# A change to a kernel

A Trainium2 kernel in raw Bass. Each change is traced through the code before it is run; then its result is given, and at the end why.

## The inputs

From the reference program:

~~~python
kernel_name = 'mk_adaln_d1_jaxref_r4_1d2b17'
_drawn_inputs = setup_inputs
def setup_inputs(seed: int=0):
    np.random.seed(seed)
    _w = jnp.asarray
    def _L0_attn_setup():
        import jax, jax.numpy as jnp
        import numpy as np
        HIDDEN = 1024
        HEAD_DIM = 128
        N_Q_HEADS = 32
        N_KV_HEADS = 8
        SLIDING_WINDOW = 256
        ROPE_THETA = 10000.0
        BATCH, SEQ = (1, 512)
        def _rope(t, pos):
            d = t.shape[-1]
            half = d // 2
            inv_freq = ROPE_THETA ** (-jnp.arange(half, dtype=jnp.float32) / half)
            ang = pos[:, None].astype(jnp.float32) * inv_freq[None, :]
            cos = jnp.cos(ang)[None, :, None, :]
            sin = jnp.sin(ang)[None, :, None, :]
            t1, t2 = (t[..., :half], t[..., half:])
            return jnp.concatenate([t1 * cos - t2 * sin, t1 * sin + t2 * cos], axis=-1)
        key = jax.random.key(seed)
        ks = jax.random.split(key, 5)
        w_scale = HIDDEN ** (-0.5)
        return {'x': jax.random.normal(ks[0], (BATCH, SEQ, HIDDEN), jnp.float32), 'wq': jax.random.normal(ks[1], (HIDDEN, N_Q_HEADS * HEAD_DIM), jnp.float32) * w_scale, 'wk': jax.random.normal(ks[2], (HIDDEN, N_KV_HEADS * HEAD_DIM), jnp.float32) * w_scale, 'wv': jax.random.normal(ks[3], (HIDDEN, N_KV_HEADS * HEAD_DIM), jnp.float32) * w_scale, 'wo': jax.random.normal(ks[4], (N_Q_HEADS * HEAD_DIM, HIDDEN), jnp.float32) * w_scale}
    _L0_attn_in = _L0_attn_setup()
    def _L0_ffn_setup():
        import jax, jax.numpy as jnp
        import numpy as np
        N_EXPERTS = 8
        TOP_K = 2
        D_MODEL = 1024
        RANK = 64
        key = jax.random.key(seed)
        k0, k1, k2, k3 = jax.random.split(key, 4)
        inputs = jax.random.normal(k0, (4, 512, D_MODEL), dtype=jnp.float32)
        gate_w = jax.random.normal(k1, (N_EXPERTS, D_MODEL), dtype=jnp.float32) * 0.02
        lora_A = jax.random.normal(k2, (N_EXPERTS, RANK, D_MODEL), dtype=jnp.float32) * 0.02
        lora_B = jax.random.normal(k3, (N_EXPERTS, D_MODEL, RANK), dtype=jnp.float32) * 0.02
        return {'inputs': inputs, 'gate_w': gate_w, 'lora_A': lora_A, 'lora_B': lora_B}
    _L0_ffn_in = _L0_ffn_setup()
    _L0_c = _w((lambda *s: np.random.randn(*s).astype(np.float32) * 0.05)(4, 1024))
    _L0_wmod = _w((lambda *s: np.random.randn(*s).astype(np.float32) * 0.05)(1024, 6 * 1024) * 1024 ** (-0.5))
    _d = {'L0_attn_x': _L0_attn_in['x'], 'L0_attn_wq': _L0_attn_in['wq'], 'L0_attn_wk': _L0_attn_in['wk'], 'L0_attn_wv': _L0_attn_in['wv'], 'L0_attn_wo': _L0_attn_in['wo'], 'L0_ffn_gate_w': _L0_ffn_in['gate_w'], 'L0_ffn_lora_A': _L0_ffn_in['lora_A'], 'L0_ffn_lora_B': _L0_ffn_in['lora_B'], 'L0_c': _L0_c, 'L0_wmod': _L0_wmod}
    _x0 = _d['L0_attn_x']
    _d['L0_attn_x'] = jax.random.normal(jax.random.fold_in(jax.random.key(seed), 1), (4, 512, 1024), dtype=_x0.dtype)
    del _x0
    return _d
def setup_inputs(seed=0):
    import zlib
    import numpy as np
    out = dict(_drawn_inputs(seed))
    spreads = {}
    factors = {'L0_ffn_gate_w': 3.524, 'L0_ffn_lora_A': 3.049, 'L0_ffn_lora_B': 3.055}
    for name, (base, spread) in spreads.items():
        noise = np.random.default_rng([zlib.crc32(name.encode()), seed]).standard_normal(out[name].shape)
        drawn = base * np.exp(spread * noise) if base else spread * noise
        out[name] = jnp.asarray(drawn.astype(out[name].dtype))
    for name, factor in factors.items():
        out[name] = (out[name] * factor).astype(out[name].dtype)
    return out
~~~

## The kernel

This version passes the check below. Parts that the changes do not touch are left out, as marked.

~~~python
from contextlib import ExitStack
import numpy as np
import concourse.bass as bass
from concourse import mybir
F32 = mybir.dt.float32
F32R = mybir.dt.float32r
U32 = mybir.dt.uint32
ALU = mybir.AluOpType
ACT = mybir.ActivationFunctionType
P = 128
BATCH, SEQ, D = 4, 512, 1024
HEADS, KV = 32, 8
GQ = HEADS // KV
# ... lines 14 to 50 left out
        "iota": np.tile(np.arange(E, dtype=np.float32), (P, 1)),
    }
def adaln_block(nc, x, wq, wk, wv, wo, gate_wT, lora_aT, lora_bT, c, wmod, cos, sin, mask, ident, iota, out):
    x_rows = x.rearrange("b s d -> (b s) d")
    out_rows = out.rearrange("b s d -> (b s) d")
    mod_d = nc.dram_tensor("mod_scratch", (6 * BATCH, D), F32, kind="Internal").ap()
    x1_d = nc.dram_tensor("x1_scratch", (BATCH * SEQ, D), F32, kind="Internal").ap()
    w_d = {kind: [nc.dram_tensor(f"w_{kind}_{z}_scratch", (KV * P, cols), F32, kind="Internal").ap() for z in ("hi", "lo")]
           for kind, cols in (("v", KT * HD), ("k", KT * HD), ("q", KT * GQ * HD), ("o", GQ * D))}
    hT_d = [nc.dram_tensor(f"hT_{z}_scratch", (BATCH * P, KT, SEQ), F32, kind="Internal").ap() for z in ("hi", "lo")]
    with ExitStack() as top:
        def sb(stack, name, shape, dt=F32):
            return stack.enter_context(nc.sbuf_tensor(name, shape, dt))
        def sem(name):
            return top.enter_context(nc.semaphore(name))
        bank = [top.enter_context(nc.psum_tensor(f"bank{i}", [P, 512], F32)) for i in range(8)]
        ident_t = sb(top, "ident_t", [P, P])
        modT = [sb(top, f"modT{l}", [P, BATCH, 2, KT]) for l in range(2)]
        cT = sb(top, "cT", [P, KT, 32])
        modcur = sb(top, "modcur", [P, 1, 2, KT])
        st2 = sb(top, "st2", [P, QT, 2, 6])
        mv2 = sb(top, "mv2", [P, BATCH, QT, 2])
        lnv2 = sb(top, "lnv2", [P, 6, BATCH * QT])
        mvb = sb(top, "mvb", [P, QT, 2])
        STATS2 = 4 * QT + 1
        s_id = sem("s_id")
        def plain(ins):
            return ins.wait_op(s_id, 16, "sem-ge")
        s_wm = [sem(f"s_wm{i}") for i in range(4)]
        s_c0 = sem("s_c0"); s_sig = sem("s_sig"); s_sil = sem("s_sil"); s_ct = sem("s_ct"); s_ctc = sem("s_ctc")
        s_mm0 = sem("s_mm0"); s_mr0 = sem("s_mr0"); s_mt0 = sem("s_mt0"); s_mod0 = sem("s_mod0")
        s_wp = [sem(f"s_wp{i}") for i in range(4)]
        s_mm1 = sem("s_mm1"); s_mr1 = sem("s_mr1"); s_mt1 = sem("s_mt1"); s_mod1 = sem("s_mod1")
        s_gt = sem("s_gt"); s_gs = sem("s_gs"); s_md = [sem("s_md0"), sem("s_md1")]
        LNB = [5, 6, 3, 4, 7]
        LATE = (2, 5, 3, 4)
        LATE_BANK = [7, 5, 5, 5]
# ... lines 88 to 93 stand in the diff
            eng.dma_start(acc[:, i % 4, :], late_source(i)).then_inc(s_wp[i % 4], 16)
        def p0_sp(eng):
            eng.dma_start(c_in[:], c.rearrange("b (k p) -> (b k) p", p=P)).then_inc(s_c0, 16)
            eng.dma_start(ident_t[:], ident).then_inc(s_id, 16)
            load_chunk(eng, 0, 5, 0)
            for k in range(KT):
                if k >= 4:
                    eng.wait_ge(s_mm0, k - 3)
                eng.dma_start(wm[k % 4][:], wmod[k * P:(k + 1) * P, 0:2 * D]).then_inc(s_wm[k % 4], 16)
                if k == 3:
                    for t, src in ((cos_t, cos), (sin_t, sin), (mask_t, mask)):
# ... lines 105 to 120 stand in the diff
            first_chunk(eng, False)
            act_ln_sqrt(eng, 0)
            for j in (0, 1, 2):
                act_chunk(eng, 0, j)
            eng.wait_ge(s_mm0, KT)
            eng.activation(swapped[0][:], bank[2][:], ACT.Copy).then_inc(s_mr0, 1)
            for k in range(KT):
                act_ln_chunk(eng, 0, k, LNB[k % 5])
                if k in (3, 5):
                    act_chunk(eng, 0, 3 if k == 3 else 4)
# ... lines 131 to 142 stand in the diff
                              row[32 * j:32 * j + BATCH, :]).then_inc(s_md[q], 16)
        def dve_late_gate(eng, q, row, mabs, msgn):
            raw = bank[LATE_BANK[q]][:, 0:256]
            eng.wait_ge(s_mm1, KT * (q + 1))
            v = 5 * q
            eng.tensor_scalar(mabs, raw, -1.0, None, ALU.mult).then_inc(s_gt, 1)
            eng.tensor_scalar(msgn, raw, 0.0, 2.0, ALU.is_ge, ALU.mult).then_inc(s_gt, 1)
            eng.wait_ge(s_gt, v + 2)
            eng.tensor_tensor(mabs, mabs, raw, ALU.max).then_inc(s_gt, 1)
            eng.tensor_scalar(msgn, msgn, -1.0, None, ALU.add).then_inc(s_gt, 1)
            eng.wait_ge(s_gt, v + 4)
            eng.tensor_scalar(mabs, mabs, 0.25, None, ALU.max).then_inc(s_gt, 1)
            eng.wait_ge(s_gt, v + 5)
            eng.tensor_tensor(row, msgn, mabs, ALU.mult).then_inc(s_gs, 1)
        def dve_late_columns(eng, q):
            s = LATE[q] % 3
            eng.wait_ge(s_mt1, q - 1)
            src = bank[6][:, 0:256].rearrange("p (c j q) -> p j c q", c=2, j=4)
            for j in range(4):
                dst = modT[1][:, :, s, 2 * j:2 * j + 2].rearrange("p b c -> p c b")
                eng.tensor_scalar(dst, src[:, j, :, 0:BATCH], float(s), None, ALU.add).then_inc(s_mod1, 1)
        def p0_dve(eng):
            eng.memset(cT[:], 0.0).then_inc(s_sil, 1)
            eng.wait_ge(s_sig, 1)
            eng.tensor_scalar(c_sig[:], c_sig[:], 1.0, None, ALU.add).then_inc(s_sil, 1)
            eng.wait_ge(s_sil, 2)
            eng.reciprocal(c_sig[:], c_sig[:]).then_inc(s_sil, 1)
            eng.wait_ge(s_sil, 3)
            eng.tensor_tensor(c_in[:], c_in[:], c_sig[:], ALU.mult).then_inc(s_sil, 1)
            eng.wait_ge(s_ct, 1)
            eng.tensor_copy(cT[:, :, 0:BATCH], bank[1][:, 0:KT * BATCH].rearrange("p (b k) -> p k b", b=BATCH)).then_inc(s_ctc, 1)
            dve_ln_stats(eng, 0, 1, lambda t: None)
            dve_ln_normalise(eng, 0)
            eng.wait_ge(s_mt0, 1)
            src = bank[1][:].rearrange("p (c j q) -> p j c q", c=4, j=4)
            for s in range(2):
                for j in range(2):
                    dst = modT[0][:, :, s, 4 * j:4 * j + 4].rearrange("p b c -> p c b")
                    eng.tensor_scalar(dst, src[:, 2 * s + j, :, 0:BATCH], float(s), None, ALU.add).then_inc(s_mod0, 1)
            eng.wait_ge(s_mod0, 4)
            dve_ln_mod(eng, 0)
            for k in range(KT):
                dve_ln_chunk(eng, 0, k)
# ... lines 186 to 192 stand in the diff
                dve_mask(eng, 0, u)
            for u in range(EARLY):
                dve_recip(eng, 0, u)
            for u in range(EARLY):
                dve_normalise(eng, 0, u)
        def pe_slice(eng, i, rows):
            q, k = divmod(i, KT)
            for j in range(4):
                m = eng.matmul(bank[LATE_BANK[q]][32 * j:32 * j + 32, 0:256], cT[:, k, :], rows[:, j * 256:(j + 1) * 256],
                               start=k == 0, stop=k == KT - 1)
            m.then_inc(s_mm1, 1)
        def pe_gate_slice(eng, i):
            if i == 0:
                eng.wait_ge(s_h, KT)
            eng.wait_ge(s_wp[i % 4], 16 * (i // 4 + 1))
            pe_slice(eng, i, acc[:, i % 4, :])
        def pe_late_turn(eng, q, row):
            eng.wait_ge(s_mr1, q - 1)
            for cc in range(2):
                m = eng.transpose(bank[6][:, cc * P:(cc + 1) * P], row[:, cc * P:(cc + 1) * P], ident_t[:])
            m.then_inc(s_mt1, 1)
        def p0_pe(eng):
            eng.wait_ge(s_id, 16)
            eng.wait_ge(s_sil, 4)
            eng.transpose(bank[1][:, 0:KT * BATCH], c_in[:], ident_t[0:KT * BATCH, 0:KT * BATCH]).then_inc(s_ct, 1)
            eng.wait_ge(s_ctc, 1)
            for k in range(KT):
                eng.wait_ge(s_wm[k % 4], 16 * (k // 4 + 1))
                for j in range(4):
                    m = eng.matmul(bank[2][32 * j:32 * j + 32, :], cT[:, k, :], wm[k % 4][:, j * 512:(j + 1) * 512],
                                   start=k == 0, stop=k == KT - 1)
                m.then_inc(s_mm0, 1)
            for k in range(5):
                pe_ln_chunk(eng, 0, k, LNB[k], 5)
            eng.wait_ge(s_mr0, 1)
            for cc in range(4):
                m = eng.transpose(bank[1][:, cc * P:(cc + 1) * P], swapped[0][:, cc * P:(cc + 1) * P], ident_t[:])
            m.then_inc(s_mt0, 1)
            eng.wait_ge(s_mod0, 4)
            eng.wait_ge(s_split, 2)
            for k in range(KT):
                eng.wait_ge(s_h, k + 1)
                if k + 5 < KT:
                    pe_ln_chunk(eng, 0, k + 5, LNB[k], 5)
                if k % 2 == 0:
                    eng.wait_ge(s_split, 4 + k // 2)
                mk = mm3(eng, bank[0][:], sl(w_k, lambda t: t[:, k, :]), sl(hT, lambda t: t[:, k, :]), k == 0, k == KT - 1)
                if k == KT - 1:
# ... lines 241 to 251 stand in the diff
                pe_scores(eng, 0, u)
            pe_project(eng, 0, "V", w_v, slice(0, HD), 1, {})
        p1 = ExitStack()
        def sl(pair, f):
            return tuple(f(t) for t in pair)
        def split_pair(stack, name, shape):
            return sb(stack, name + "_hi", shape, F32R), sb(stack, name + "_lo", shape, F32R)
        with ExitStack() as a:
            wm = [sb(a, f"wm{i}", [P, 2 * D]) for i in range(4)]
        w_o = split_pair(p1, "w_o", [P, GQ, D])
        qo = split_pair(p1, "qo", [P, GQ, SEQ])
        kt_ = split_pair(p1, "kt_", [P, SEQ])
        v_ = split_pair(p1, "v_", [P, QT, HD])
        w_q = split_pair(p1, "w_q", [P, KT, GQ * HD])
        w_k = split_pair(p1, "w_k", [P, KT, HD])
        w_v = split_pair(p1, "w_v", [P, KT, HD])
        hT = split_pair(p1, "hT", [P, KT, SEQ])
        acc = sb(p1, "acc", [P, QT, D])
        stage = [sb(p1, f"stage{i}", [P, 1024]) for i in range(2)]
        swapped = [sb(p1, f"swapped{i}", [P, SEQ]) for i in range(2)]
        rotated = [sb(p1, f"rotated{i}", [P, SEQ]) for i in range(2)]
        with ExitStack() as a:
            c_in = sb(a, "c_in", [BATCH * KT, P])
            c_sig = sb(a, "c_sig", [BATCH * KT, P])
            mrow = sb(a, "mrow", [P, 256])
            mabs = sb(a, "mabs", [P, 256])
            msgn = sb(a, "msgn", [P, 256])
        prob = sb(p1, "prob", [P, GQ, 3 * P])
        cos_t = sb(p1, "cos_t", [P, SEQ])
        sin_t = sb(p1, "sin_t", [P, SEQ])
        mask_t = sb(p1, "mask_t", [P, 3 * P])
        nbias = sb(p1, "nbias", [P, UNITS])
        rowsum = sb(p1, "rowsum", [P, UNITS])
        rrow = sb(p1, "rrow", [P, UNITS])
        stats = sb(p1, "stats", [P, QT, 2, 6])
        mv = sb(p1, "mv", [P, QT, 2])
# ... lines 288 to 294 left out
        with ExitStack() as a:
            lx = sb(a, "lx", [P, D])
            lf = sb(a, "lf", [P, KT, P])
            l_hi, l_lo = split_pair(a, "l", [P, KT, P])
        p1.close()
        part_row, part_abs, part_sgn = (lf[:, 2 * i:2 * i + 2, :].rearrange("p k n -> p (k n)") for i in range(3))
        s_cst = sem("s_cst")
        s_stage = [sem("s_stage0"), sem("s_stage1")]
        s_split = sem("s_split")
        s_proj = sem("s_proj")
        s_wo = sem("s_wo")
        s_act = sem("s_act")
        s_dve = sem("s_dve")
        s_swp = sem("s_swp"); s_rs = sem("s_rs"); s_ra = sem("s_ra"); s_rh = sem("s_rh")
        s_qk = sem("s_qk")
        s_vt = sem("s_vt"); s_vh = sem("s_vh"); s_v = sem("s_v")
        s_S = sem("s_S"); s_msk = sem("s_msk"); s_exp = sem("s_exp"); s_rl = sem("s_rl"); s_nrm = [sem(f"s_nrm{h}") for h in range(GQ)]
        s_T = sem("s_T"); s_pth = sem("s_pth"); s_ptl = sem("s_ptl"); s_pv = sem("s_pv"); s_oh = sem("s_oh"); s_ol = sem("s_ol")
        s_xb = [sem(f"s_xb{t}") for t in range(QT)]
        s_ga = sem("s_ga"); s_x1 = sem("s_x1")
        s_ln = sem("s_ln"); s_sq = sem("s_sq"); s_xn = sem("s_xn"); s_lnT = sem("s_lnT"); s_lna = sem("s_lna"); s_lnh = sem("s_lnh"); s_h = sem("s_h")
        s_fin = sem("s_fin"); s_acc0 = sem("s_acc0"); s_mc1 = sem("s_mc1")
        LN_STEPS = 3 * QT + 8
        s_wor = sem("s_wor"); s_st2 = sem("s_st2")
        s_lx = sem("s_lx"); s_lst = sem("s_lst"); s_lsq = sem("s_lsq"); s_lxn = sem("s_lxn"); s_lt = sem("s_lt")
        s_laf = sem("s_laf"); s_lhi = sem("s_lhi"); s_llo = sem("s_llo"); s_hst = sem("s_hst"); s_hl = [sem(f"s_hl{i}") for i in range(KT // 2)]
        TILE_STEPS = 3 + 8
        s_ws = [sem(f"s_ws{j}") for j in range(NC)]
        s_dv = sem("s_dv"); s_dk = sem("s_dk"); s_do = sem("s_do"); s_vk = sem("s_vk"); s_lw = [sem("s_lw0"), sem("s_lw1")]; s_dq = [sem(f"s_dq{c}") for c in range(KT // 2)]
        def bank_free(eng, n, name):
            before = {"Q1": 1, "Q2": 2, "Q3": 3, "V": 4}
            if name in before:
                eng.wait_ge(s_rs, 5 * n + before[name])
        def chunk_source(j, g):
            if j == 0 or j == 5:
                w = wv if j == 0 else wk
                return w[:, bass.ds(g * HD, HD)].rearrange("(k p) n -> p k n", p=P), "p (k n) -> p k n", dict(n=HD)
            if j <= 4:
                k = 2 * (j - 1)
                return wq[k * P:(k + 2) * P, bass.ds(g * GQ * HD, GQ * HD)].rearrange("(k p) n -> p k n", p=P), "p (k n) -> p k n", dict(k=2)
            return wo[bass.ds(g * GQ * HD + (j - 6) * HD, HD), :], None, None
        def load_chunk(eng, slot, j, g):
            src, pat, kw = chunk_source(j, g)
            dst = stage[slot][:]
            if pat:
                dst = dst.rearrange(pat, **kw)
            eng.dma_start(dst, src).then_inc(s_stage[slot], 16)
        def sp_chunk(eng, n, j):
            eng.wait_ge(s_split, 10 * n + j + 1)
            load_chunk(eng, (1 + j) % 2, j, (n + 1) % KV if j == 5 else n % KV)
        def flat(j, z):
            if j in (0, 5):
                return (w_v if j == 0 else w_k)[z][:].bitcast(F32).rearrange("p k n -> p (k n)")
            if j <= 4:
                return w_q[z][:, 2 * (j - 1):2 * j, :].bitcast(F32).rearrange("p k n -> p (k n)")
            return w_o[z][:, j - 6, :].bitcast(F32)
        def kept(j, z, g):
            kind, c = ("v", 0) if j == 0 else ("k", 0) if j == 5 else ("q", j - 1) if j <= 4 else ("o", j - 6)
            return w_d[kind][z][bass.ds(g * P, P), c * 1024:(c + 1) * 1024]
        def sp_keep(eng, j, g):
            for z in range(2):
                eng.dma_start(kept(j, z, g), flat(j, z)).then_inc(s_ws[j], 16)
        def sp_fetch(eng, j, g, landed):
            for z in range(2):
                eng.dma_start(flat(j, z), kept(j, z, g)).then_inc(landed, 16)
        def sp_tile_load(eng, n, rows):
            eng.wait_ge(s_pv, QT * n)
            eng.dma_start(lx[:], rows).then_inc(s_lx, 16)
        def sp_tile_store(eng, b, t):
# ... lines 364 to 370 stand in the diff
            sp_fetch(eng, 0, n % KV, s_dv)
            eng.wait_ge(s_proj, 6 * n + 2)
            sp_fetch(eng, 5, (n + 1) % KV, s_dk)
            if before_o:
# ... lines 375 to 380 stand in the diff
                i = KT * q + k
                c = i - KT
                if c >= 2:
                    eng.wait_ge(s_mm1, i - 1)
                eng.dma_start(stage[c % 2][:], late_source(i)).then_inc(s_lw[c % 2], 16)
        def sp_reload(eng, b1):
            n = b1 * KV
            eng.wait_ge(s_vk, n - 1)
            eng.wait_ge(s_hst, 32 * QT * b1)
            for q in range(KT // 2):
                if q == KT // 4:
                    eng.wait_ge(s_proj, 6 * n + 1)
                for z in range(2):
                    eng.dma_start(hT[z][:, 2 * q:2 * q + 2, :].bitcast(F32), hT_d[z][bass.ds(b1 * P, P), 2 * q:2 * q + 2, :]).then_inc(s_hl[q], 16)
        def sp_groups(eng, b, rows, store):
            for t in range(QT):
                n = b * KV + 1 + t
                sp_direct_group(eng, n, lambda: sp_tile_load(eng, n, rows(t)))
                if store:
                    sp_tile_store(eng, b, t)
            if store:
                with eng.Fori(1 + QT, KV) as g:
                    sp_direct_group(eng, b * KV + g)
            else:
# ... lines 405 to 412 stand in the diff
            last = BATCH - 1
            for j in range(NC - 2):
                eng.wait_ge(s_split, j + 3)
                sp_keep(eng, j, 0 if j != 5 else 1)
            for t in range(QT):
                n = 1 + t
                for j in range(NC):
                    if j == 2:
                        sp_tile_load(eng, n, x_tile(0, t))
                    sp_chunk(eng, n, j)
                    jj, nn = (NC - 2 + j, n - 1) if j < 2 else (j - 2, n)
                    sp_keep(eng, jj, (nn + 1) % KV if jj == 5 else nn)
                sp_tile_store(eng, 0, t)
            with eng.Fori(1 + QT, KV) as n:
                for j in range(NC):
                    sp_chunk(eng, n, j)
                    jj, nn = (NC - 2 + j, n - 1) if j < 2 else (j - 2, n)
                    sp_keep(eng, jj, (nn + 1) % KV if jj == 5 else nn)
            for j in (NC - 2, NC - 1):
                eng.wait_ge(s_split, 10 * (KV - 1) + j + 3)
                sp_keep(eng, j, KV - 1)
            sp_reload(eng, 1)
            for j in range(NC):
                eng.wait_ge(s_ws[j], 32 * KV)
            sp_direct_group(eng, KV)
            with eng.Fori(1, last) as b:
                sp_groups(eng, b, lambda t: x_tile(b, t), True)
                sp_reload(eng, b + 1)
                sp_direct_group(eng, (b + 1) * KV)
            eng.wait_ge(s_x1, 16 * QT + 16)
            sp_groups(eng, last, lambda t: x1_d[t * P:(t + 1) * P, :], False)
        s_hi = sem("s_hi")
        def chunk(j):
            slot = (1 + j) % 2
            if j == 0:
                dst = sl(w_v, lambda w: w[:])
            elif j <= 4:
                dst = sl(w_q, lambda w: w[:, 2 * (j - 1):2 * j, :])
            elif j == 5:
                dst = sl(w_k, lambda w: w[:])
            else:
                dst = sl(w_o, lambda w: w[:, j - 6, :])
            src = stage[slot][:]
            if len(dst[0].shape) == 3:
                src = src.rearrange("p (k n) -> p k n", n=dst[0].shape[2])
            return slot, dst, src
        def act_chunk(eng, n, j):
            slot, dst, src = chunk(j)
            if j == 0:
                eng.wait_ge(s_proj, 6 * n + 1)
            elif j == 5:
                eng.wait_ge(s_proj, 6 * n + 2)
            elif j == 6:
                eng.wait_ge(s_wo, 8 * n + 1)
            if not (isinstance(n, int) and n == 0):
                eng.wait_ge(s_ws[j], 32 * n)
            eng.wait_ge(s_stage[slot], 16 * (5 * n + (1 + j) // 2 + 1))
            eng.activation(dst[0], src, ACT.Copy).then_inc(s_hi, 1)
        def pool_chunk(eng, n, j):
            slot, dst, src = chunk(j)
            eng.wait_ge(s_hi, 10 * n + j + 2)
            eng.tensor_tensor(dst[1], src, dst[0].bitcast(F32), ALU.subtract).then_inc(s_split, 1)
        def first_chunk(eng, pool):
            slot, dst, src = chunk(5)
            if pool:
                eng.wait_ge(s_hi, 1)
                eng.tensor_tensor(dst[1], src, dst[0].bitcast(F32), ALU.subtract).then_inc(s_split, 1)
# ... lines 480 to 488 stand in the diff
                pool_chunk(eng, 0, j)
            eng.wait_ge(s_mm1, KT)
            plain(eng.memset(acc[:], 0.0)).then_inc(s_acc0, 1)
# ... lines 492 to 499 stand in the diff
            with eng.Fori(1, BATCH) as b:
                eng.wait_ge(s_fin, 2 * QT * b)
                plain(eng.memset(acc[:], 0.0)).then_inc(s_acc0, 1)
        def mm3(eng, o, st, mv_, start, stop):
            eng.matmul(o, st[0], mv_[0], start=start, stop=False)
            eng.matmul(o, st[0], mv_[1], start=False, stop=False)
            return eng.matmul(o, st[1], mv_[0], start=False, stop=stop)
        def pe_project(eng, n, name, w, cols, bk, waits, between=lambda k: None):
            bank_free(eng, n, name)
            for k in range(KT):
                if k in waits:
                    eng.wait_ge(*waits[k])
                m = mm3(eng, bank[bk][:], sl(w, lambda t: t[:, k, cols]), sl(hT, lambda t: t[:, k, :]), k == 0, k == KT - 1)
                if k == KT - 1:
                    m.then_inc(s_proj, 1)
                between(k)
        SBANK = [bank[2], bank[3], bank[4]]
        def pe_tile(eng, n, i):
            eng.wait_ge(s_lxn, i + 1)
            eng.wait_ge(s_ptl, UNITS * (n + 1))
            for k in range(KT):
                m = eng.transpose(bank[5 + k // 4][:, (k % 4) * P:(k % 4 + 1) * P], lx[:, k * P:(k + 1) * P], ident_t[:])
            m.then_inc(s_lt, 1)
        def wo_bank(half, fill):
            return bank[1] if fill and half < FILL else SBANK[half % 3]
        def pe_wo(eng, n, half, fill, direct):
            t, c = divmod(half, 2)
            if half == 0:
                if direct:
                    eng.wait_ge(s_do, 128 * (n - (KV - 1)))
                else:
                    eng.wait_ge(s_split, 10 * n + 12)
            if c == 0:
                eng.wait_ge(s_ol, QT * n + t + 1)
            if fill and 1 <= half < FILL:
                eng.wait_ge(s_wor, 8 * n + half + 1)
# ... lines 536 to 573 left out
        def pe_attention(eng, n, k_at, fill, k_direct, b1=None, o_direct=True):
            for u in range(UNITS):
# ... lines 576 to 583 left out
                if u in k_at:
                    k = k_at.index(u)
                    if k == 0:
                        if k_direct:
                            eng.wait_ge(s_dk, 32 * (n - (KV - 1)))
                        else:
                            eng.wait_ge(s_split, 10 * n + 8)
# ... lines 591 to 608 left out
        def pe_qv(eng, n, direct, tile=None, part=None):
            for h in range(GQ):
                def between(k):
                    if part is not None and h < 3 and k % 4 == 3:
                        pe_part_slice(eng, KT * part + 2 + 2 * h + k // 4)
                    if part in (2, 3) and h == 3 and k == 5:
                        pe_late_turn(eng, part, part_row)
# ... lines 616 to 618 left out
                if h == 0:
                    waits = {2 * q: (s_dq[q], 32 * (n - (KV - 1))) if direct else (s_split, 10 * n + 4 + q) for q in range(4)}
# ... lines 621 to 634 left out
        def pe_ln_chunk(eng, b1, k, bk, depth=2):
# ... lines 636 to 666 left out
        def pe_groups(eng, b, ln):
# ... lines 668 to 675 left out
            if not ln:
                for g in range(1 + QT, KV):
# ... lines 678 to 684 left out
                    pe_qv(eng, n, True, part=q)
# ... lines 686 to 693 left out
        def act_rope(eng, n, r, split, early=True):
# ... lines 695 to 701 left out
            eng.activation(swapped[slot][half:HD, :], bk[0:half, :], ACT.Copy).then_inc(s_act, 1)
            if split and 1 <= r < GQ:
                act_chunk(eng, n, 5 + r)
            if r == GQ and early:
                for u in range(EARLY):
                    act_exp(eng, n, u)
            dst = kt_[0][:] if r == 0 else qo[0][:, r - 1, :]
            eng.wait_ge(s_ra, 5 * n + r + 1)
            eng.activation(dst, rotated[slot][:], ACT.Copy).then_inc(s_rh, 1)
            if split and r == GQ - 1:
                act_chunk(eng, n, NC - 1)
        def act_exp(eng, n, u):
            w = P * len(key_tiles(u // GQ))
            tile = prob[:, u % GQ, 0:w]
            eng.wait_ge(s_msk, UNITS * n + u + 1)
            eng.activation(tile, tile, ACT.Exp, bias=nbias[:, u:u + 1], scale=-1.0,
                           accum_out=rowsum[:, u:u + 1]).then_inc(s_exp, 1)
        def act_project_split(eng, n, tile=None):
            for j in (0, 1):
                act_chunk(eng, n, j)
            act_rope(eng, n, 0, True)
            act_chunk(eng, n, 2)
            if tile is not None:
                act_tile_sqrt(eng, tile)
            for j in (3, 4, 5):
                act_chunk(eng, n, j)
            for r in range(1, 1 + GQ):
                act_rope(eng, n, r, True)
                if r <= 2 and tile is not None:
                    act_tile(eng, tile, range(4 * (r - 1), 4 * r))
            if tile is not None:
                eng.wait_ge(s_hst, 32 * (tile + 1))
        def act_project(eng, n, batch_done=None, tile=None, part=None):
            act_rope(eng, n, 0, False)
            if tile is not None:
                act_tile_sqrt(eng, tile)
            for r in range(1, 1 + GQ):
# ... lines 739 to 746 stand in the diff
                if r == 2 and batch_done is not None:
                    act_store_x1(eng, batch_done)
            if tile is not None:
                eng.wait_ge(s_hst, 32 * (tile + 1))
            if part == 1:
                eng.wait_ge(s_md[1], 64)
        def act_tile_sqrt(eng, i):
            eng.wait_ge(s_lst, TILE_STEPS * i + 4)
            eng.activation(lnv[:, 1, 0:1], lnv[:, 0, 0:1], ACT.Sqrt).then_inc(s_lsq, 1)
        def act_tile(eng, i, ks):
            eng.wait_ge(s_lt, i + 1)
            for k in ks:
                ins = eng.activation(lf[:, k, :], bank[5 + k // 4][:, (k % 4) * P:(k % 4 + 1) * P], ACT.Identity,
                                     bias=modcur[:, 0, 0, k:k + 1], scale=modcur[:, 0, 1, k:k + 1])
            if ks[-1] == KT - 1:
                ins.then_inc(s_laf, 1)
                eng.wait_ge(s_laf, i + 2)
                eng.activation(l_hi[:], lf[:], ACT.Copy).then_inc(s_lhi, 1)
        def act_attention(eng, n, b, more=True):
            for s in range(UNITS + LAG):
                if s == LA:
                    eng.wait_ge(s_proj, 6 * n + 7)
                    eng.wait_ge(s_qk, 5 * n + 4)
                    eng.activation(swapped[1][:], bank[1][:], ACT.Copy).then_inc(s_act, 1)
                if s == V_TURN:
                    eng.wait_ge(s_vt, n + 1)
                    eng.activation(v_[0][:], bank[7][:].rearrange("p (t d) -> p t d", d=HD), ACT.Copy).then_inc(s_act, 1)
                u = s - LAG
                if 0 <= u < UNITS:
                    i, h = divmod(u, GQ)
                    eng.wait_ge(s_T, UNITS * n + u + 1)
                    if h == 0 and i >= 2:
                        eng.wait_ge(s_pv, QT * n + i - 1)
                    if u == 0:
                        eng.wait_ge(s_x1, 16 * QT * b + 16)
                    nk = len(key_tiles(i))
                    eng.activation(pT[i % 2][0][:, 0:nk, h * P:(h + 1) * P],
# ... lines 784 to 830 left out
        def act_groups(eng, b, ln):
# ... lines 832 to 842 left out
            else:
                for g in range(1 + QT, KV):
                    n = b * KV + g
                    act_attention(eng, n - 1, b)
                    act_project(eng, n, part=g - QT)
# ... lines 848 to 855 left out
        def dve_rope(eng, n, r, early=True, between=lambda: None):
# ... lines 857 to 878 left out
            eng.tensor_tensor(lo, rotated[slot][:], hi.bitcast(F32), ALU.subtract).then_inc(s_qk, 1)
        def dve_wo(eng, n, half, fill=True):
# ... lines 881 to 884 left out
        def dve_outputs(eng, n, i):
            eng.wait_ge(s_oh, QT * n + i + 1)
            o = OBANK[:].rearrange("p (h q) -> p h q", q=P)
            eng.tensor_tensor(qo[1][:, :, i * P:(i + 1) * P], o, qo[0][:, :, i * P:(i + 1) * P].bitcast(F32),
                              ALU.subtract).then_inc(s_ol, 1)
# ... lines 890 to 904 left out
        def dve_attention(eng, n, b, last=False, fill=True):
            for s in range(EARLY + 1, UNITS + LAG):
# ... lines 907 to 915 left out
                if 0 <= u < UNITS:
# ... lines 917 to 920 left out
                    eng.tensor_tensor(lo, bank[5 + u % 2][:, 0:nk * P].rearrange("p (b q) -> p b q", q=P), hi.bitcast(F32),
                                      ALU.subtract).then_inc(s_ptl, 1)
                if s < UNITS + 1:
                    dve_normalise(eng, n, s - 1)
                if s == V_TURN:
                    eng.wait_ge(s_act, 7 * n + 7)
                    eng.tensor_tensor(v_[1][:], bank[7][:].rearrange("p (t d) -> p t d", d=HD), v_[0][:].bitcast(F32),
                                      ALU.subtract).then_inc(s_v, 1)
# ... lines 929 to 968 left out
        def dve_ln_chunk(eng, b1, k):
            eng.wait_ge(s_lnh, KT * b1 + k + 1)
            eng.tensor_tensor(hT[1][:, k, :], rotated[k % 2][:], hT[0][:, k, :].bitcast(F32), ALU.subtract).then_inc(s_h, 1)
        def dve_tile(eng, i, between):
            eng.wait_ge(s_llo, i + 1)
            ln_ops(eng, lambda _: lx, stats[:, 0:1], mv[:, 0:1], lnv[:, :, 0:1], TILE_STEPS, TILE_STEPS * i, s_lst, 1,
                   lambda _: eng.wait_ge(s_lx, 16 * (i + 1)), between, lambda _: None)
            eng.tensor_scalar(lx[:], lx[:], lnv[:, 3, 0:1], lnv[:, 5, 0:1], ALU.mult, ALU.add).then_inc(s_lxn, 1)
        def dve_tile2(eng, g):
            eng.wait_ge(s_lx, 16 * (QT * (BATCH - 1) + g))
            dve_stats2(eng, 0, lx, mvb[:, 0, :], 4 * g - 3)
            eng.wait_ge(s_st2, 4 * g)
            eng.tensor_copy(mv2[:, 0, bass.ds(g - 1, 1), :].rearrange("p o s -> p (o s)"), mvb[:, 0, :]).then_inc(s_st2, 1)
        def dve_tile_lo(eng, i):
            eng.wait_ge(s_lhi, i + 1)
            eng.tensor_tensor(l_lo[:], lf[:], l_hi[:].bitcast(F32), ALU.subtract).then_inc(s_llo, 1)
        def dve_boundary(eng, b):
            n = b * KV + (KV - 1)
            dve_rope(eng, n + 1, 0)
            for half in range(FILL, 8):
                dve_wo(eng, n, half)
                if half in (5, 6):
                    dve_residual(eng, b, half - 5, b + 2)
            for t in (2, 3):
                dve_residual(eng, b, t, b + 2)
            for r in range(1, 1 + GQ):
                dve_rope(eng, n + 1, r)
        def dve_split_groups(eng):
            with eng.Fori(1, 1 + QT) as n:
                dve_attention(eng, n - 1, 0, fill=False)
                eng.wait_ge(s_acc0, 1)
                dve_wo(eng, n - 1, 0, False)
                dve_wo(eng, n - 1, 1, False)
                dve_rope(eng, n, 0, between=lambda: dve_wo(eng, n - 1, 2, False))
                def between():
                    dve_wo(eng, n - 1, 3, False)
                    eng.wait_ge(s_lsq, n)
                dve_tile(eng, n - 1, between)
# ... lines 1007 to 1012 stand in the diff
                dve_wo(eng, n - 1, 0, False)
                dve_wo(eng, n - 1, 1, False)
                dve_rope(eng, n, 0, between=lambda: dve_wo(eng, n - 1, 2, False))
                for half in range(3, 8):
                    dve_wo(eng, n - 1, half, False)
                for r in range(1, 1 + GQ):
                    dve_rope(eng, n, r)
            dve_attention(eng, KV - 1, 0)
        def p1_dve(eng):
            last = BATCH - 1
            eng.wait_ge(s_laf, 1)
            dve_ln_mod(eng, 1)
            dve_split_groups(eng)
            dve_boundary(eng, 0)
            with eng.Fori(1, last) as b:
                eng.wait_ge(s_laf, b * QT + 1)
                dve_ln_mod(eng, b + 1)
                dve_groups(eng, b, True)
                dve_boundary(eng, b)
            dve_groups(eng, last, False)
        def dve_group(eng, n, b, part=None):
            dve_attention(eng, n - 1, b)
            dve_rope(eng, n, 0)
            for half in range(FILL, 8):
                dve_wo(eng, n - 1, half)
            for r in range(1, 1 + GQ):
                if part in (2, 3) and r == GQ:
                    dve_late_columns(eng, part)
                dve_rope(eng, n, r)
                if part == 1 and r == 3:
                    dve_late_gate(eng, 1, part_row, part_abs, part_sgn)
        def dve_groups(eng, b, ln):
            with eng.Fori(1, 1 + QT) as g:
                n = b * KV + g
                dve_attention(eng, n - 1, b)
                dve_rope(eng, n, 0)
# ... lines 1049 to 1060 left out
                for r in range(1, 1 + GQ):
                    if ln and r == 3:
                        dve_tile_lo(eng, i)
# ... lines 1064 to 1165 left out
        def act_normalise2(eng, t, tiles=range(QT)):
# ... lines 1167 to 1227 left out
        def p2_pool(eng):
            eng.wait_ge(u_gh, 1)
            eng.tensor_tensor(gT[1][:], g_raw[:], gT[0][:].bitcast(F32), ALU.subtract).then_inc(u_gl, 1)
            for c in range(4):
                eng.wait_ge(u_ah, c + 1)
                ks = slice(2 * c, 2 * c + 2)
                eng.tensor_tensor(aT_lo[:, ks, :], a_raw[:, ks, :], aT_hi[:, ks, :].bitcast(F32), ALU.subtract).then_inc(u_al, 1)
            for c in range(ET):
                eng.wait_ge(u_bh, c + 1)
                eng.tensor_tensor(bT_lo[:, c, :], b_raw[:, c, :], bT_hi[:, c, :].bitcast(F32), ALU.subtract).then_inc(u_bl, 1)
# ... lines 1238 to 1249 left out
        def dve_chain2(eng, r, part):
# ... lines 1251 to 1254 left out
            if part == 0:
# ... lines 1256 to 1276 left out
        def dve_h2(eng, t, k):
            eng.wait_ge(u_lnh, KT * t + k + 1)
            eng.tensor_tensor(h2_lo[k][:], hf[k % 2][:], h2_hi[k][:].bitcast(F32), ALU.subtract).then_inc(u_h2, 1)
        def dve_gate(eng, t):
# ... lines 1281 to 1294 left out
            do(eng.tensor_tensor(gv[:, 0, :], top8[:, :, 1], top8[:, :, 0], ALU.subtract))
# ... lines 1296 to 1319 left out
        def dve_u(eng, t, i):
            g = t * QT + i
            eng.wait_ge(u_uh, g + 1)
            eng.tensor_tensor(usT[g % 3][1][:], bank[5][:].rearrange("p (c q) -> p c q", q=P), usT[g % 3][0][:].bitcast(F32),
                              ALU.subtract).then_inc(u_ul, 1)
# ... lines 1325 to 1336 left out
        def p2_dve(eng):
# ... lines 1338 to 1346 left out
            for t in range(BATCH):
# ... lines 1348 to 1352 left out
                if t1 < BATCH:
# ... lines 1354 to 1358 left out
                    for part in range(2):
                        dve_chain2(eng, t1, part)
# ... lines 1361 to 1459 left out
        def _(eng):
            eng.sem_inc(s_split, 1)
            eng.sem_inc(s_llo, 1)
# ... lines 1463 to 1510 left out
~~~

## The check

Each version is built for the chip and then run in the instruction-level simulator with its race detector on. The run must end, and the outputs must be finite and agree with the reference within bounds. A version can fail by a data race, a semaphore race, a deadlock, NaN or inf, wrong values, a read of memory that it has not written, or a refusal by the build. The simulator fills memory that was never written with NaN and refuses most reads of bytes that still belong to an earlier tile.

## Change 1, to the kernel above

~~~diff
--- before.py
+++ after.py
@@ -88,6 +88,9 @@
         def late_source(i):
             part, k = LATE[i // KT], i % KT
             return wmod[k * P:(k + 1) * P, part * D:(part + 1) * D]
+        def first_load(eng, j):
+            eng.wait_ge(s_split, j + 1)
+            load_chunk(eng, (1 + j) % 2, j, 1 if j == 5 else 0)
         def gate_slice(eng, i):
             if i >= 4:
                 eng.wait_ge(s_mm1, i - 3)
@@ -105,16 +108,14 @@
                         eng.dma_start(t[:], src).then_inc(s_cst, 16)
                 j = {3: 0, 4: 1, 6: 2}.get(k)
                 if j is not None:
-                    eng.wait_ge(s_split, j + 1)
-                    load_chunk(eng, (1 + j) % 2, j, 0)
+                    first_load(eng, j)
             for j in (3, 4):
-                eng.wait_ge(s_split, j + 1)
-                load_chunk(eng, (1 + j) % 2, j, 0)
+                first_load(eng, j)
             for i in range(KT):
                 gate_slice(eng, i)
-                for j in {3: (5, 6), 5: (7,), 7: (8, 9)}.get(i, ()):
-                    eng.wait_ge(s_split, j + 1)
-                    load_chunk(eng, (1 + j) % 2, j, 1 if j == 5 else 0)
+                for j in {3: (5, 6), 7: (7, 8, 9)}.get(i, ()):
+                    first_load(eng, j)
+            sp_store_gate(eng, 0, mrow)
         def p0_act(eng):
             eng.wait_ge(s_c0, 16)
             eng.activation(c_sig[:], c_in[:], ACT.Exp, scale=-1.0).then_inc(s_sig, 1)
@@ -131,12 +132,10 @@
             act_rope(eng, 0, 0, True)
             act_chunk(eng, 0, 5)
             for r in range(1, 1 + GQ):
-                if r == GQ:
-                    act_store_gate(eng, 0, mrow)
                 act_rope(eng, 0, r, True, False)
             for u in range(EARLY):
                 act_exp(eng, 0, u)
-        def act_store_gate(eng, q, row):
+        def sp_store_gate(eng, q, row):
             eng.wait_ge(s_gs, q + 1)
             for j in range(4):
                 eng.dma_start(mod_d[LATE[q] * BATCH:(LATE[q] + 1) * BATCH, j * 256:(j + 1) * 256],
@@ -186,7 +185,7 @@
             eng.wait_ge(s_cst, 48)
             for r in range(1 + GQ):
                 dve_rope(eng, 0, r, False)
-                if r == 3:
+                if r == 2:
                     dve_late_gate(eng, 0, mrow[:], mabs[:], msgn[:])
             eng.wait_ge(s_md[0], 64)
             for u in range(EARLY + 1):
@@ -241,11 +240,12 @@
                     mk.then_inc(s_proj, 1)
                 mq = mm3(eng, bank[1][:], sl(w_q, lambda t: t[:, k, 0:HD]), sl(hT, lambda t: t[:, k, :]), k == 0, k == KT - 1)
             mq.then_inc(s_proj, 1)
+            for i in range(4):
+                pe_gate_slice(eng, i)
             for h in range(1, GQ):
                 def gate(k, h=h):
-                    if h < 3 and k % 4 == 3:
-                        for i in (4 * h + k // 2 - 5, 4 * h + k // 2 - 4):
-                            pe_gate_slice(eng, i)
+                    for i in {(1, 7): (4, 5), (2, 3): (6, 7)}.get((h, k), ()):
+                        pe_gate_slice(eng, i)
                 pe_project(eng, 0, f"Q{h}", w_q, slice(h * HD, (h + 1) * HD), 1 - h % 2, {}, gate)
             eng.wait_ge(s_wor, 1)
             for u in range(LA):
@@ -364,7 +364,7 @@
             eng.wait_ge(s_llo, b * QT + t + 2)
             for z, tile in enumerate((l_hi, l_lo)):
                 eng.dma_start(hT_d[z][bass.ds((b + 1) * P, P), :, t * P:(t + 1) * P], tile[:].bitcast(F32)).then_inc(s_hst, 16)
-        def sp_direct_group(eng, n, before_o=None):
+        def sp_direct_group(eng, n, before_o=None, with_o=lambda j: None):
             eng.wait_ge(s_proj, 6 * n + 1)
             for j in range(1, 5):
                 sp_fetch(eng, j, n % KV, s_dq[j - 1])
@@ -375,6 +375,7 @@
                 before_o()
             eng.wait_ge(s_wo, 8 * n + 1)
             for j in range(6, NC):
+                with_o(j)
                 sp_fetch(eng, j, n % KV, s_do)
         def sp_part_slices(eng, q, ks):
             for k in ks:
@@ -405,8 +406,10 @@
                 for g in range(1 + QT, KV):
                     q = g - QT
                     sp_part_slices(eng, q, (0, 1))
-                    sp_direct_group(eng, b * KV + g, lambda: sp_part_slices(eng, q, (2, 3)))
-                    sp_part_slices(eng, q, (4, 5, 6, 7))
+                    sp_direct_group(eng, b * KV + g, lambda: sp_part_slices(eng, q, (2, 3)),
+                                    lambda j: sp_part_slices(eng, q, {6: (4, 5), 8: (6,), 9: (7,)}.get(j, ())))
+                    if q == 1:
+                        sp_store_gate(eng, 1, part_row)
         def x_tile(b, t):
             return x_rows[bass.ds((b + 1) * SEQ + t * P, P), :]
         def p1_sp(eng):
@@ -480,9 +483,6 @@
             else:
                 eng.wait_ge(s_stage[slot], 16)
                 eng.activation(dst[0], src, ACT.Copy).then_inc(s_hi, 1)
-        def pool_tile(eng, i):
-            eng.wait_ge(s_lhi, i + 1)
-            eng.tensor_tensor(l_lo[:], lf[:], l_hi[:].bitcast(F32), ALU.subtract).then_inc(s_llo, 1)
         def p1_pool(eng):
             first_chunk(eng, True)
             for j in range(NC):
@@ -492,8 +492,6 @@
             with eng.Fori(1, 1 + QT) as n:
                 for j in range(NC):
                     pool_chunk(eng, n, j)
-                    if j == 7:
-                        pool_tile(eng, n - 1)
             with eng.Fori(1 + QT, KV) as n:
                 for j in range(NC):
                     pool_chunk(eng, n, j)
@@ -739,8 +737,6 @@
                 if part in (2, 3) and r == 3:
                     eng.wait_ge(s_mm1, KT * (part + 1))
                     eng.activation(part_row, bank[LATE_BANK[part]][:, 0:256], ACT.Copy).then_inc(s_mr1, 1)
-                if part == 1 and r == GQ:
-                    act_store_gate(eng, 1, part_row)
                 act_rope(eng, n, r, False)
                 if r <= 2 and tile is not None:
                     act_tile(eng, tile, range(4 * (r - 1), 4 * r))
@@ -1007,6 +1003,8 @@
                 for half in range(4, 8):
                     dve_wo(eng, n - 1, half, False)
                 for r in range(1, 1 + GQ):
+                    if r == 3:
+                        dve_tile_lo(eng, n - 1)
                     dve_rope(eng, n, r)
             with eng.Fori(1 + QT, KV) as n:
                 dve_attention(eng, n - 1, 0, fill=False)
~~~

### Trace

1. Hunks in order.
 - `first_load`: helper, waits `s_split >= j + 1`, fills `stage[(1 + j) % 2]`.
 - `p0_sp`: same loads, chunk 7 moves from after gate slice 5 to after slice 7; then `sp_store_gate(eng, 0, mrow)` on SP.
 - `p0_act`: store of gate 0 leaves ACT; function renamed; `mod_d`, `s_gs`, `s_md`.
 - `p0_dve`: `dve_late_gate(0)` after rope 2, not 3; bank 7, `mrow`, `mabs`, `msgn`.
 - `p0_pe`: slices 0-3 before Q1, 4-5 at (h=1,k=7), 6-7 at (h=2,k=3).
 - `sp_direct_group`: hook `with_o` before each w_o fetch.
 - `sp_groups`: slices 4-7 in that hook; gate 1 store on SP after the q=1 group.
 - Pool loses `pool_tile`: `l_lo`, `s_lhi`, `s_llo`.
 - `act_project`: store of gate 1 leaves ACT.
 - `dve_split_groups`: gains `dve_tile_lo(eng, n - 1)` before rope 3.

2. Stage slots in phase 0. `eng.sem_inc(s_split, 1)` gives 1, `first_chunk` 2, and `pool_chunk(j)` gives j+3. `first_load(7)` waits 8, which is chunk 5 split, the previous user of slot 0. Loads 8 and 9 wait 9 and 10, chunks 6 and 7. The slot argument and the `1 if j == 5 else 0` group match the old calls for every j (0 to 4 use 0). Closed.

3. Does the later chunk 7 starve ACT? ACT takes chunk 7 inside rope 2. SP issues its load after `gate_slice(7)`, which waits `s_mm1 >= 4`. PE now completes slices 0-3 before Q1, needing `s_h >= 8` and `s_wp[0..3] >= 16`. Those four loads are issued after `first_load(4)`, whose wait is `s_split >= 5`, chunk 2, which ACT converts before its LN loop. Before slices 4 and up SP also needs `s_split` 6 and 7, chunks 3 and 4, converted inside the LN loop. Nothing there waits for rope 2. No cycle.

4. PE slices. Trip i=4 waits `s_wp[0] >= 32`; SP issued it on `s_mm1 >= 1`, after slice 0 read `acc[:, 0, :]`. Slice 7 waits `s_wp[3] >= 32`, issued on `s_mm1 >= 4`. The order 0..7 holds with k=0 start and k=7 stop. Is bank 7 free this early? LN chunk 4 used it (`LNB[4]`), and `s_h >= 8` follows DVE's low part of chunk 7, itself behind ACT's `s_lnh` for every chunk. The four outputs start at partitions 0, 32, 64, 96, so each quadrant has one accumulation group; the Trainium skill's PSUM page makes the cleared zero region bank by quadrant. Q1, Q2 and Q3 use banks 0, 1, 0, leaving bank 7's bits alone.

5. Can the late gate after rope 2 deadlock? It waits `s_mm1 >= 8`, reached in Q2 at k=3. Q2 needs `s_rs >= 2`, from ropes 0 and 1; Q1 needs 1. Both precede on DVE. Q3 needs 3, from rope 2, also earlier. The gate reads bank 7 after slice 7's last matmul, and matmuls complete in program order by the TensorE page. Its steps keep the waits `v + 2`, `v + 4`, `v + 5`, so each in-place read-after-write stays guarded. `mrow`, `mabs`, `msgn` alias `prob`; with `c_in` and `c_sig` they take 4 KiB of its 6 KiB. `prob` is not touched until DVE's `s_md[0] >= 64`.

6. Store of gate 0 on SP. It waits `s_gs >= 1` after load 9. Load 9 needs chunk 7 split, obtainable from step 3; load 8 needs chunk 6, from ACT's rope 1. ACT's chunks 8 and 9 need only loads already issued ahead of the wait. DVE's gate needs rope 2, which needs chunk 7's load, also ahead. Four DMAs of 16 make 64, matching DVE's wait. ACT does not itself wait on `s_md[0]`; was that needed? ACT's `act_exp` waits `s_msk`, which DVE raises after `s_md[0] >= 64`, so ACT's later work is ordered. The readers of `mod_d` are left out.

7. Last-batch hook, q=1, n=29. `before_o` brings slices 10 and 11 as before. After `s_wo >= 8n + 1`, j=6: slice 12 waits `s_mm1 >= 11` (slice 10, PE at h=0,k=3), slice 13 waits 12 (slice 11, h=0,k=7). At j=8 slice 14 waits 13 (slice 12, h=1,k=3); at j=9 slice 15 waits 14 (slice 13, h=1,k=7). All happen in `pe_qv(n)`, whose weights w_q are fetched at the top of the same SP group and whose h<3 slices wait for loads already issued at each turn. Does that PE stretch need w_o of n? Only `pe_wo(n)` waits `s_do`, a group later. The old code also issued slices 12 on after the `s_wo` wait, so that wait opens no new dependence. The four fetches still add 128. Stage parity: slices 12/14 and 13/15 use slots 0 and 1, each reload behind its reader. q=3: slice 31 waits `s_mm1 >= 30`, likewise.

8. Gate 1 store. SP waits `s_gs >= 2`, from DVE after rope 3 of that group, needing `s_mm1 >= 16`, slice 15 at h=2,k=7; its load is issued before. ACT rope 4 runs on, then ACT waits `s_md[1] >= 64`, still present, before part 2 rewrites `part_row`. SP's next slices come after the store; PE needs them only past slice 15. No cycle. The parameter g is a Python int there, so `q == 1` is decided at build time.

9. Pool to DVE for `l_lo`. `s_llo` begins at 1. For n=1, `dve_tile(0)` waits `s_llo >= 1`, passes; `dve_tile_lo(0)` raises it to 2; SP's `sp_tile_store(0, 0)` waits `0 + 0 + 2`. n=4: `s_llo` 5, store waits 5. After the loop `dve_groups` continues at the same count. Without the addition the removal would hang; the two balance with one increment per tile.

10. Can DVE's wait on `s_lhi >= n` before rope 3 block? ACT raises it in `act_tile` after rope 2, which needs `s_ra` from DVE's rope 2, already issued. ACT's chunk 7 in rope 2 needs SP's load at `s_split >= 10n + 8`, chunk 5, from ACT before rope 1 and Pool, which no longer waits for anything but `s_hi`. `act_tile` needs `s_lt`, from `pe_tile` after `s_lxn` (DVE's `dve_tile`, earlier) and `s_ptl >= UNITS * (n' + 1)`. PE's exact call place is left out, but ACT already needs half of it after rope 1, so PE reaches it without rope 3. No cycle.

11. Buffers of the tile. Next `dve_tile_lo` writes `l_lo` after `s_lhi` of the next tile; ACT got there only past `s_hst >= 32 * (tile + 1)`, the completed stores. The same wait protects `lf` and `l_hi`. The store follows DVE's `s_llo`. Both DVE inputs are 128-partition SBUF tensors starting in one quadrant, so the VectorE page's hang case does not arise. `acc` memset on Pool keeps its own `s_mm1` and `s_fin` waits.

12. Weighing: no fault stands. The riskiest new access is the SP store of `mrow` against `prob`'s alias, closed by `eng.wait_ge(s_md[0], 64)` on DVE. The riskiest new wait is DVE's `s_lhi`, closed by ACT's order of rope 2 then `act_tile`. The forecast is a pass, with leftover doubt in the omitted `pe_qv` and `mod_d` reader lines.

Verdict before the run: it passes the check (chance of passing: 88 in 100).

### Result

The version passed the check. It also gave the right result on a Trainium2 chip.

## Why change 1 passed

A near version failed with a data race:

~~~text
RaceCondition: Single-core race (core 0)
WRITE(stage0) without proper synchronization with prior op READ(stage0) which is Pool instruction #6, but this WRITE is only synchronized with Pool instructions through #4. The current op is SDMA packets on HWDGE queue of SP (qSPDynamicHW) engines 0,1,2,3,4,5,6,7,8,9,10,11,12,13,14,15 (#12 on engine 0).
Prior Instruction I-1175 :  PL TensorTensor wait:S[s_hi]>=1 out=[dt.float32r@w_k_lo_set:[[1024, 128], [1, 1024]]] in=[dt.float32@stage0_set:[[1024, 128], [1, 1024]], dt.float32@w_k_hi_set:[[1024, 128], [1, 1024]]] op=AluOpType.subtract  update:S[s_split]++1
[cut]
~~~

From that version to this one:

~~~diff
--- before.py
+++ after.py
@@ -90,6 +90,5 @@
             return wmod[k * P:(k + 1) * P, part * D:(part + 1) * D]
         def first_load(eng, j):
-            if j:
-                eng.wait_ge(s_split, j)
+            eng.wait_ge(s_split, j + 1)
             load_chunk(eng, (1 + j) % 2, j, 1 if j == 5 else 0)
         def gate_slice(eng, i):
@@ -342,5 +341,5 @@
             eng.dma_start(dst, src).then_inc(s_stage[slot], 16)
         def sp_chunk(eng, n, j):
-            eng.wait_ge(s_split, 10 * n + j)
+            eng.wait_ge(s_split, 10 * n + j + 1)
             load_chunk(eng, (1 + j) % 2, j, (n + 1) % KV if j == 5 else n % KV)
         def flat(j, z):
~~~

`first_load` now issues every phase-0 load into `stage` after the opening `load_chunk(eng, 0, 5, 0)`, so its wait must cover the last reader of the slot. `eng.sem_inc(s_split, 1)` makes 1, `first_chunk` makes 2 and `pool_chunk` of chunk j makes j + 3. From j = 2 on, load j refills the slot of chunk j - 2, whose split gives j + 1, exactly `eng.wait_ge(s_split, j + 1)`. Load 1 refills `stage[0]` after `first_chunk`, at 2; load 7 waits for 8, chunk 5.

The near version waited only for j. Load 1 then needed 1, which the initial `sem_inc` supplies before Pool has read anything. The message names that Pool read: `TensorTensor` with `wait:S[s_hi]>=1`, writing `w_k_lo` from `stage0`, ordered only through #4 while the read is #6. The SP write is likely load 1, since the message does not name it. Its `sp_chunk` had the same shortfall: chunk j - 2 of group n ends at 10n + j + 1, and 10n + j is one split early. The message does not show that place failing.

The rule comes from the code's counts; the message confirms the unordered pair. In the passing kernel the inline `eng.wait_ge(s_split, j + 1)` protected it. The chip run covers this version; the near one on a chip is not run.

The trace in hindsight. The forecast was right. Step 2 decided it: its counts (1, then 2, then j + 3) are the ones the near version breaks, though it worked out loads 7, 8 and 9 and not load 1, and `sp_chunk`'s formula was applied only once, in step 10, to chunk 7 (10n + 8, chunk 5). Step 10 says Pool "no longer waits for anything but `s_hi`": true inside the split loop, but `p1_pool` also waits `s_mm1` for `KT` before it and `s_fin` later; no conclusion changes. Step 10 also says ACT needs "half of it" after rope 1; `pe_tile` raises `s_lt` only after its last transpose, so ACT already needs all of it there, which makes the argument stronger. Steps 7 and 10 rest partly on left-out lines, the rest of `pe_qv` and the call place of `pe_tile`; step 6 leaves the readers of `mod_d` open. The pass shows no deadlock or race there in the simulator, and the chip run gave the right result.

To carry over. When waits on a staging slot are folded into a helper, count the semaphore's initial increment and check the first refill of each slot against its last reader, not just the later refills.
